# A change to a kernel

A Trainium2 kernel in raw Bass. Each change is traced through the code before it is run; then its result is given, and at the end why.

## The inputs

From the reference program:

~~~python
kernel_name = 'mk_conv_seq_d2_conv_nhwc64_r4_99efa2'
~~~

The reference program's inputs, by name, type and shape:

~~~text
x: float32 [4, 64, 64, 16]
L0_conv_g1: float32 [16]
L0_conv_b1: float32 [16]
L0_conv_g2: float32 [16]
L0_conv_b2: float32 [16]
L0_conv_w_te: float32 [16, 32]
L0_conv_b_te: float32 [32]
L0_conv_w_fc: float32 [64, 64]
L0_conv_b_fc: float32 [64]
L0_conv_w_tp: float32 [32, 16]
L0_conv_b_tp: float32 [16]
L0_conv_w_fe: float32 [16, 32]
L0_conv_b_fe: float32 [32]
L0_conv_w_dw: float32 [3, 3, 1, 32]
L0_conv_b_dw: float32 [32]
L0_conv_w_fp: float32 [32, 16]
L0_conv_b_fp: float32 [16]
L1_conv_w_hidden: float32 [16, 192]
L1_conv_w_qkv: float32 [3, 3, 192, 192]
L1_conv_w_out: float32 [64, 16]
L1_conv_ln1_scale: float32 [16]
L1_conv_ln1_bias: float32 [16]
L1_conv_ln2_scale: float32 [64]
L1_conv_ln2_bias: float32 [64]
~~~

## The kernel

This version passes the check below. Parts that the changes do not touch are left out, as marked.

~~~python
from contextlib import ExitStack
import numpy as np
import concourse.bass as bass
from concourse import mybir
F32, BF16 = mybir.dt.float32, mybir.dt.bfloat16
ACT = mybir.ActivationFunctionType
ALU = mybir.AluOpType
AX = mybir.AxisListType
P = 128
NB, S, C = 4, 64, 16
G2 = NB // 2
H0 = 32
U = S // 2 + 1
S2 = S + 2
HID = 192
CH = HID // 3
SL, NC = 32, 30
TAPS = 9
SLOTS = 8 + 2
PAD_STORES, PART_STORES, CHUNK_LOADS, FIRST_LOADS = 3, 2, 3 + 4, 3 + 1
FULL = P // C
LANES = ((2, 9, 1, 1), (9, 10, 0, 2))
GROUPS = ((0, 3 * C), (3 * C, 3 * C), (6 * C, 2 * C))
UV = U * S
EPS0, EPS1 = 1e-3, 1e-6
NX = 4
NW = S // NX
WJ = NX + 2
KW = WJ * C + WJ
WARM = 7
FPN = 96
def columns(*sizes):
    at, place = 0, {}
    for name, n in sizes:
        place[name] = (at, at + n)
        at += n
    return place, at
FIRST, NFIRST = columns(("f1a", 4 * U), ("f1b", 4 * U), ("mask", 2), ("sign", 1))
MORE, NMORE = columns(("dre", S), ("selre", S), ("selim", S), ("nselim", S), ("ev", 2 * S), ("e2", P), ("ident", P),
                      ("fq", P), ("fk", P), ("inv4", CH))
TAPC, NTAPC = columns(("rep", KW), ("onessel", KW), ("one1", KW))
MIX_BANKS = (7, 3, 4, 0, 1, 5, 6, 7, 3, 4, 0, 1, 5, 7, 3, 4, 0, 1, 5, 7)
F1_GROUPS = [(g, slice(c, min(c + n, C))) for g in range(G2) for c, n in ((0, 3), (3, 3), (6, 3), (9, 3), (12, 2), (14, 2))]
F1_VECTOR, F1_SCALAR = (4, 5, 6, 8, 10), (0, 1, 2, 3, 7, 9, 11)
SPLIT = [(d, w) for w in range(3) for d in range(3) if (d, w) != (2, 2)]
VECS = "b_te b1 g1 b_fc g2 b2 b_dw ln1_scale ln1_bias".split()
WTS, NWTS = columns(("teT", NB * C), ("te", H0), ("fc", 4 * H0), ("fc2", 4 * H0), ("vecs", len(VECS)), ("tp", 2 * C), ("fe", H0),
                    ("bfe", H0), ("dw", 3 * NX * H0), ("wfp", FPN), ("wo", 2 * C), ("b_tp", C), ("b_fp", C), ("hid", 2 * H0))
def constants():
    first, more, taps = np.zeros((P, NFIRST)), np.zeros((P, NMORE)), np.zeros((C, NTAPC))
    def put(name, a):
        for place, k in ((FIRST, first), (MORE, more), (TAPC, taps)):
            if name in place:
                lo, hi = place[name]
                k[:a.shape[0], lo:hi] = a.reshape(a.shape[0], hi - lo)
# ... lines 56 to 88 left out
    pr, pc = np.meshgrid(np.arange(8), np.arange(8), indexing="ij")
# ... lines 90 to 99 left out
    put("fq", np.tile(np.concatenate([fr, fi, fr, fi]).T, (2, 1)))
    put("fk", np.tile(np.concatenate([fr, fi, fi, fr]).T, (2, 1)))
    pair = (np.arange(32) >= len(slots))[:, None]
    put("inv4", np.concatenate([ir, np.where(pair, ii, -ir), np.where(pair, 0, ii), np.where(pair, 0, ii)]))
    put("rep", np.concatenate([np.tile(np.eye(C), (1, WJ)), np.zeros((C, WJ))], 1))
# ... lines 105 to 112 left out
def laid_out(i):
    w = np.zeros((P, NWTS), np.float32)
    def put(name, a, row=0, at=0):
        lo = WTS[name][0] + at
        w[row:row + a.shape[0], lo:lo + a.shape[1]] = a
# ... lines 118 to 120 left out
    for r in range(2):
        put("fc", i["L0_conv_w_fc"][H0 * r:H0 * r + H0], at=2 * H0 * r)
        put("fc2", i["L0_conv_w_fc"][0:H0], at=2 * H0 * r)
    copies = {"g1": 8, "b_fc": 2, "b_dw": 4, "ln1_scale": 8, "ln1_bias": 8}
    for n, v in enumerate(VECS):
        a = i[("L1_conv_" if v.startswith("ln") else "L0_conv_") + v]
        put("vecs", np.tile(a, copies.get(v, 1))[:, None], at=n)
# ... lines 128 to 147 left out
def two_blocks(nc, x, weights, wqkv, first, more, taps, ones_rows, norm2, out):
    with ExitStack() as ctx:
        def sb(name, shape, dtype=F32):
            return ctx.enter_context(nc.sbuf_tensor(name, shape, dtype))
        def sem(name):
            return ctx.enter_context(nc.semaphore(name))
        psum = ctx.enter_context(nc.psum_tensor("psum", [P, 8 * 512], F32))
        bank = [psum[:, 512 * i:512 * i + 512] for i in range(8)]
        padded = nc.dram_tensor("padded", (SLOTS, C, NB, 8 * S2), F32, kind="Internal").ap()
        parts = nc.dram_tensor("parts", (NB, 8, C, 3, 8 * S2), BF16, kind="Internal").ap()
        kf, km, kt, wt = sb("kf", [P, NFIRST]), sb("km", [P, NMORE]), sb("kt", [C, NTAPC]), sb("wt", [P, NWTS])
        def const(name, rows=P):
            for place, k in ((FIRST, kf), (MORE, km), (TAPC, kt), (WTS, wt)):
                if name in place:
                    lo, hi = place[name]
                    return k[0:min(rows, k.shape[0]), lo:hi]
        def vec(name, rows=P):
            n = WTS["vecs"][0] + VECS.index(name)
            return wt[0:rows, n:n + 1]
        xt = sb("xt", [P, G2, S, C])
        x1 = sb("x1", [P, G2, S, C])
        x2 = sb("x2", [P, G2, S, C])
# ... lines 170 to 173 left out
        spec = sb("spec", [P, 2 * UV])
        hc = spec[:, UV:2 * UV]
        tr = sb("tr", [P, G2, 2, 10, S2])
        UW = S * S2
        arena = sb("arena", [P, 4 * UW])
# ... lines 179 to 208 left out
        stat = sb("stat", [P, 2, 4, 8])
        flat = lambda a: a[:, :, :, :].rearrange("p g x c -> p (g x c)")
        spare = arena[:, UW:2 * UW]
        kh, pr = spare[:, 0:1024], spare[:, 1024:2048]
        yt = spare[:, 2048:4096].rearrange("p (i e n) -> p i e n", i=4, e=2)
        oc = flat(zp)[:, 0:3 * 512].rearrange("p (i n) -> p i n", i=3)
        oq = flat(zp)[:, 3 * 512:4 * 512]
        qkv = [a.rearrange("p (e t n) -> p e t n", e=2, t=4) for a in
               (spec[:, 0:8 * HID], spec[:, 8 * HID:16 * HID], flat(sq)[:, 0:8 * HID], flat(x1)[:, 0:8 * HID])]
        fin = flat(sq)[:, 8 * HID:8 * HID + 512].rearrange("p (i n) -> p i n", i=2)
        ot = xt
        tap_rows = zp[0:C, 1].rearrange("p x c -> p (x c)").rearrange("p (x t y) -> p x t y", x=8, t=2)
        tap_tile = zp[0:C, 0].rearrange("p x c -> p (x c)")[:, 0:8 * P].rearrange("p (i t n) -> p i t n", i=2, t=4)
        weighted_v = [[spec[:, 8 * HID * q + 512 * r:8 * HID * q + 512 * r + 512] for r in range(2)] for q in range(2)]
        spent = tile[:, :, :, :].rearrange("p i t n -> p (i t n)")
        fin_last = spent[:, 0:512].rearrange("p (i n) -> p i n", i=2)
        oq_last = spent[:, 512:1024]
        ld_x0 = [sem(f"ld_x0{h}") for h in range(2)]
        ld_x1, ld_first, ld_more, ld_taps, ld_w, ld_q, ld_ones = map(
            sem, "ld_x1 ld_first ld_more ld_taps ld_w ld_q ld_ones".split())
        ready0, zero9, tr_zero = sem("ready0"), sem("zero9"), sem("tr_zero")
# ... lines 230 to 246 left out
        tiled, qkv_mm, qkv_ev = sem("tiled"), sem("qkv_mm"), sem("qkv_ev")
        fk_mm, f_mm, k_ev, prod, o_mm = sem("fk_mm"), sem("f_mm"), sem("k_ev"), sem("prod"), sem("o_mm")
        o_summed, o_centred, o_squared, o_var, o_sd, o_norm, gated = map(sem, "o_summed o_centred o_squared o_var o_sd o_norm gated".split())
        yt_mm, yt_ev, pj_mm, pj_ev, out_add, out_st = map(sem, "yt_mm yt_ev pj_mm pj_ev out_add out_st".split())
        ld_n2, tiled9 = sem("ld_n2"), sem("tiled9")
        gv_ready, bv_ready, weighted = sem("gv_ready"), sem("bv_ready"), sem("weighted")
        block = ctx.enter_context(nc.Block())
        def spans(n):
            return slice(512 * n, min(512 * n + 512, UV))
        def planes(g):
            return sq[:, g].rearrange("p x c -> p (x c)").rearrange("p (c x) -> p c x", c=C)
        def f1_bank(j):
            return bank[(0, 1, 2, 3, 4, 5, 0, 1, 2, 3, 4, 0)[j]]
        def f1_evac(copy, j):
            g, cs = F1_GROUPS[j]
            n = cs.stop - cs.start
            src = f1_bank(j)[:, 0:4 * U * n].rearrange("p (c b u) -> p c b u", c=n, b=4)
            return copy(f1[:, :, 2 * g:2 * g + 2, :, cs].rearrange("p u b r c -> p c (b r) u"), src)
        def mix_bank(n, turn):
            return bank[MIX_BANKS[NB * n + turn]]
        def f2_bank(n):
            return bank[(0, 1, 2, 5, 6)[n]]
        def ht_rows(m):
            return range(8 * m, 8 * m + 8) if m < 3 else (range(24, 28), range(28, 31), range(31, U))[m - 3]
        def ht_bank(m):
            return bank[{3: 3, 5: 4}.get(m, 6)]
        def w_evac(copy, j):
            g, t4 = divmod(j, 4)
            src = bank[t4][0:WJ * C, :].rearrange("p (t b y) -> p t b y", t=4, b=2)
            return copy(uw[0:WJ * C, 4 * t4:4 * t4 + 4, 2 * g:2 * g + 2, 1:S + 1], src)
        def xs(h):
            return slice(S // 2 * h, S // 2 * (h + 1))
        def half_no(k, g, h):
            return 2 * (G2 * k + g) + h + 1
        def parts_ready(b):
            return b + 3 + 2 * (b // 2)
        def part_of(i, b2):
            return tr9[:, b2, i, 1:9, 1:S + 1]
        def part_store(b, s0, s1, lane, t0):
            return (parts[b, s0 - 2:s1 - 2].rearrange("s c i n -> (s c) i n"),
                    tr9[C * lane:C * (lane + s1 - s0), b % 2, :, t0:t0 + 8, :].rearrange("p i t y -> p i (t y)"))
        def left_of(g, b2):
            return xc[:, g].rearrange("p x c -> p (x c)").rearrange("p (b t y) -> p b t y", b=2, t=8)[:, b2]
        def tr_bank(g, i):
            return bank[(0, 6)[g] + i]
        def x1_bank(j):
            return bank[4 + j]
        def where(n):
            j, r = divmod(n, 4)
            w, b2 = divmod(j, 2)
            return w // 2, w % 2, b2, r // 2, r % 2
# ... lines 298 to 313 left out
        def gather_tap(copy, n):
            for h in range(2):
                a = tap_rows[:, :, h, 32 * n:32 * n + 32].rearrange("p x (t y) -> p t x y", t=4)
                o = copy(tap_tile[:, n, 2 * h:2 * h + 2].rearrange("p a (q x y) -> p (a q) x y", q=2, x=8), a)
            return o
        def unit_cols(u):
            w, p = divmod(u, 2)
            x0 = 32 * (w % 2) + 16 * p
            return w // 2, slice(x0, x0 + 16)
        def unit_after(i):
            return 2 * (i // 4) + i % 4 - 2 if i >= 0 and i % 4 >= 2 else None
        def v_of(i):
            return qkv[i % 4][:, :, :, 2 * CH:3 * CH].rearrange("p e t c -> p (e t) c")
        def o_bank(i):
            return bank[6 if i < 15 else 4]
        def conv_base(n):
            return {0: 4, 2: 6}.get(n, 0)
        def half_banks(e):
            return psum[:, 1024 * (1 - e):1024 * (2 - e)].rearrange("p (q s n) -> p q s n", q=2, s=2)
        def half_of(a, e):
            return a[:, 512 * e:512 * e + 512].rearrange("p (q n) -> p q n", q=2)
        def yt_bank(i):
            return bank[7 if i < 15 else 0]
        def unit_bank(u):
            return bank[7 if u < 7 else 1]
        def fin_of(u):
            return fin if u < 7 else fin_last
        def gd_of(j):
            g, t4 = divmod(j, 4)
            return gd[:, 4 * t4:4 * t4 + 4, 2 * g:2 * g + 2, :]
        @block.sync
        def _(sp_):
# ... lines 346 to 371 left out
            def store_parts(b):
                sp_.wait_ge(part_dve, parts_ready(b))
                for lane in LANES:
                    sp_.dma_start(*part_store(b, *lane)).then_inc(st9_dma[b], 16)
# ... lines 376 to 393 left out
            def load_tap():
                slots = padded.rearrange("s c b n -> (s c) b n")
                src = bass.AP(padded.tensor, slots[2 * C:2 * C + 1, 0, 2:2 * S2].offset, [[NB * 8 * S2, C], [C * NB * 8 * S2, 8], [1, 2 * S2 - 2]])
                sp_.wait_ge(w_mm, 8)
                sp_.dma_start(tap_rows.rearrange("p x t y -> p x (t y)")[:, :, 0:2 * S2 - 2], src).then_inc(im_first, 16)
            def load_chunk(g, th, b2):
                load_taps(2 * g + b2, 4 * th, 4 * th + 4, im_ld[b2][th])
                load_last(2 * g + b2, 4 * th, 4 * th + 4, im_ld[b2][th])
# ... lines 402 to 417 left out
            for th in range(2):
                for b2 in range(2):
                    sp_.wait_ge(tiled, 8 * th + 4 * b2 + 4)
                    sp_.wait_ge(tiled9, 8 * th + 4 * b2 + 4)
                    load_chunk(1, th, b2)
            ov = out.rearrange("(g b) y x c -> g (b y) x c", g=G2)
            for u in range(8):
                g, cols = unit_cols(u)
                sp_.wait_ge(out_add, u + 1)
                sp_.dma_start(ov[g, :, cols, :], ot[:, g, cols, :]).then_inc(out_st, 16)
            sp_.wait_ge(out_st, 16 * 8)
        @block.gpsimd
        def _(pool):
            pool.memset(eps[:, 0:1], EPS0).then_inc(ready0, 1)
            pool.memset(eps[:, 1:2], EPS1).then_inc(ready0, 1)
            pool.memset(ht[:, U:U + 8, :], 0.0).then_inc(ready0, 1)
            pool.memset(zp[:, :, 0:S2:S2 - 1, :], 0.0).then_inc(zp_zero, 1)
            pool.wait_ge(ld_first, 16)
            pool.wait_ge(ld_w, 16)
            pool.tensor_scalar(smix[:, :], const("mask"), vec("g1"), None, ALU.mult).then_inc(smix_done, 1)
            pool.memset(tr[:, :, :, :, :], 0.0).then_inc(tr_zero, 1)
            pool.memset(tr9[:, :, :, :, :], 0.0).then_inc(zero9, 1)
            def per_channel(name):
                return const(name).rearrange("p (a c) -> p a c", a=1).broadcast_to([P, S // 2, C])
            pool_links = [0]
            def pool_link(ins_):
                ins_.then_inc(pool_chain, 1)
                pool_links[0] += 1
                pool.wait_ge(pool_chain, pool_links[0])
            def split(left, a, part, signal):
                pool_link(pool.tensor_copy(part[0], a))
                pool_link(pool.tensor_tensor(left, a, part[0], ALU.subtract))
                pool_link(pool.tensor_copy(part[1], left))
                pool.tensor_tensor(part[2], left, part[1], ALU.subtract).then_inc(signal, 1)
            pool.wait_ge(w9_ready, 1)
            split(w9[:, 1, :], w9[:, 0, :], [w9s[:, i, :] for i in range(3)], w9_split)
            for g in range(G2):
                for h in range(2):
                    pool.wait_ge(centred, half_no(0, g, h))
                    pool.tensor_tensor(xt[:, g, xs(h)], xt[:, g, xs(h)], per_channel("b_tp"), ALU.add).then_inc(xb_done, 1)
            pool.wait_ge(m2_mm, 5)
            pool.memset(uw[0:WJ * C, :, :, 0:S2:S2 - 1], 0.0).then_inc(uw_zero, 1)
            for g in range(G2):
                for h in range(2):
                    pool.wait_ge(z_done, half_no(1, g, h))
                    pool.tensor_tensor(x1[:, g, xs(h)], x1[:, g, xs(h)], per_channel("b_fp"), ALU.add).then_inc(x1b_done, 1)
            def along(i):
                return ln2[:, i:i + 1, :].broadcast_to([P, 8, CH])
            pool.wait_ge(ld_n2, 16)
            def gate(i):
                y = oc[:, i % 3].rearrange("p (t c) -> p t c", t=8)
                pool.wait_ge(o_norm, i + 1)
                pool_link(pool.tensor_tensor(y, y, along(0), ALU.mult))
                pool_link(pool.tensor_tensor(y, y, along(1), ALU.add))
                pool.tensor_tensor(y, y, v_of(i), ALU.mult).then_inc(gated, 1)
            def weigh(i):
                pool.wait_ge(qkv_ev, 2 * i + 2)
                pool.wait_ge(gated, i - 1)
                for r, ready in enumerate((gv_ready, bv_ready)):
                    pool.tensor_tensor(weighted_v[i - 14][r].rearrange("p (t c) -> p t c", t=8), v_of(i), along(r), ALU.mult).then_inc(ready, 1)
            for i in range(13):
                gate(i)
            weigh(14)
            gate(13)
            weigh(15)
        @block.scalar
        def _(act):
            act.dma_start(kf[:, :], first).then_inc(ld_first, 16)
            act.dma_start(kt[:, :], taps).then_inc(ld_taps, 16)
            tables = []
            def load_table(func):
                act.activation(eps[:, 2 + len(tables):3 + len(tables)], eps[:, 0:1], func)
                tables.append(func)
            def square(k, g, halves=(0, 1)):
                for h in halves:
                    act.wait_ge(centred, half_no(k, g, h))
                    act.activation(sq[:, g, xs(h)], xc[:, g, xs(h)], ACT.Square).then_inc(squared, 1)
# ... lines 495 to 499 left out
            def part(g, i, b2):
                if i == 0:
                    act.wait_ge(zero9, 1)
                    act.wait_ge(tr_ev, 2 * g + 2)
                    if g == 1:
                        act.wait_ge(st9_dma[b2], 16 * PART_STORES)
                    act.copy(part_of(0, b2), tr[:, g, b2, 1:9, 1:S + 1]).then_inc(part_act, 1)
                else:
                    act.wait_ge(part_dve, 4 * g + b2 + 1)
                    act.copy(part_of(1, b2), left_of(g, b2)).then_inc(part_act, 1)
            def store_parts():
                act.wait_ge(part_dve, parts_ready(0))
                for lane in LANES:
                    act.dma_start(*part_store(0, *lane)).then_inc(st9_dma[0], 16)
            def gather9(n):
                chunk_landed(act, n)
                if n >= 2:
                    act.wait_ge(qkv_mm, n - 1)
                    gather_into(act.copy, tile9, ui9_pairs, 4, n).then_inc(tiled9, 1)
                else:
                    gather_tap(act.copy, n).then_inc(tiled9, 1)
# ... lines 521 to 604 left out
            def root(i):
                act.wait_ge(o_var, i + 1)
                act.activation(stat[:, i % 2, 2, :], stat[:, i % 2, 1, :], ACT.Sqrt, bias=eps[:, 1:2], scale=1.0 / CH).then_inc(o_sd, 1)
            def turned(i):
                act.wait_ge(yt_mm, i + 1)
                if i >= 4:
                    act.wait_ge(pj_mm, unit_after(i - 2 if i % 4 < 2 else i - 4) + 1)
                act.copy(yt[:, i % 4].rearrange("p e n -> p (e n)"), yt_bank(i)[:, :]).then_inc(yt_ev, 1)
            def conv_out(n):
                act.wait_ge(qkv_mm, n + 1)
                if n >= 8:
                    act.wait_ge(gated, n // 2 - 3)
                act.copy(qkv[n // 2 % 4][:, n % 2].rearrange("p (a t) c -> p a (t c)", a=2),
                         psum[:, 512 * conv_base(n):512 * conv_base(n) + 1024].rearrange("p (a n) -> p a n", a=2)[:, :, 0:2 * HID]).then_inc(qkv_ev, 1)
            def k_out(i):
                act.wait_ge(fk_mm, i + 1)
                if i >= 1:
                    act.wait_ge(prod, i)
                act.copy(kh, psum[:, 2048:3072]).then_inc(k_ev, 1)
            def k_out_half(e):
                act.wait_ge(f_mm, 16 + e)
                act.wait_ge(prod, 15)
                act.copy(half_of(kh, e), half_banks(e)[:, :, 1, :]).then_inc(k_ev, 1)
            def o_square(i):
                act.wait_ge(o_centred, i + 1)
                if 1 <= i < 15:
                    act.wait_ge(o_var, i)
                act.activation(oq if i < 15 else oq_last, oc[:, i % 3], ACT.Square).then_inc(o_squared, 1)
            def unit_out(u):
                act.wait_ge(pj_mm, u + 1)
                if 1 <= u < 7:
                    act.wait_ge(out_add, u)
                act.copy(fin_of(u)[:, 0].rearrange("p (x s y) -> p x s y", x=8, s=4),
                         unit_bank(u)[:, 0:256].rearrange("p (s x y) -> p x s y", s=4, x=8)).then_inc(pj_ev, 1)
            for s in range(16):
                if s >= 2:
# ... lines 641 to 648 left out
                if s < 15 and s != 1:
                    gather9(2 * s + 2)
                u = unit_after(s - 4)
                if u is not None:
                    unit_out(u)
                conv_out(2 * s + 1)
                if s == 1:
# ... lines 656 to 662 left out
                        part(1, s - 1, b2)
            k_out_half(0)
            k_out_half(1)
            turned(12)
            o_square(14)
            turned(13)
            o_square(15)
            root(14)
            root(15)
            turned(14)
            turned(15)
            unit_out(6)
            unit_out(7)
        @block.vector
        def _(dve):
            done = [0]
            def link(ins_):
                ins_.then_inc(chain, 1)
                done[0] += 1
                dve.wait_ge(chain, done[0])
            def bc(a):
                return a.rearrange("p (x a) -> p x a", a=1).broadcast_to([P, S // 2, C])
            def centre(g, h, src):
                link(dve.tensor_reduce(out=st[:, g, 0, xs(h)], in_=src[:, g, xs(h)], axis=AX.X, op=ALU.add))
                spread(g, h, src)
            def spread(g, h, src):
                dve.scalar_tensor_tensor(out=xc[:, g, xs(h)], in0=bc(st[:, g, 0, xs(h)]), scalar=-1.0 / C, in1=src[:, g, xs(h)],
                                         op0=ALU.mult, op1=ALU.add).then_inc(centred, 1)
            def variance(k, g, halves=(0, 1)):
                for h in halves:
                    dve.wait_ge(squared, half_no(k, g, h))
                    dve.tensor_reduce(out=st[:, g, 1, xs(h)], in_=sq[:, g, xs(h)], axis=AX.X, op=ALU.add).then_inc(var_sum, 1)
            def normalise(k, g, dst, halves=(0, 1)):
                for h in halves:
                    dve.wait_ge(sd_done, half_no(k, g, h))
                    link(dve.reciprocal(st[:, g, 3, xs(h)], st[:, g, 2, xs(h)]))
                    dve.tensor_tensor(dst[:, xs(h)], xc[:, g, xs(h)], bc(st[:, g, 3, xs(h)]), ALU.mult).then_inc(z_done, 1)
            def split(g, i, images=(0, 1)):
                dve.wait_ge(tr_mm, 2 * g + 2)
                for b2 in images:
                    dve.wait_ge(part_act, 4 * g + 2 * i + b2 + 1)
                    if i == 0:
                        dve.tensor_tensor(left_of(g, b2), tr[:, g, b2, 1:9, 1:S + 1], part_of(0, b2), ALU.subtract).then_inc(part_dve, 1)
                    else:
                        dve.tensor_tensor(part_of(2, b2), left_of(g, b2), part_of(1, b2), ALU.subtract).then_inc(part_dve, 1)
# ... lines 708 to 807 left out
                    dve.wait_ge(w_mm, 8)
                    w_evac(dve.tensor_copy, 7).then_inc(w_dve, 1)
                    split(0, 1, (1,))
            def groups(a):
                return a.rearrange("p (t c) -> p t c", t=8)
            def per_group(a):
                return a.rearrange("p (t a) -> p t a", a=1).broadcast_to([P, 8, CH])
            def product(i):
                dve.wait_ge(k_ev, i + 1)
                dve.wait_ge(f_mm, i + 1)
                if i >= 1:
                    dve.wait_ge(o_mm, i)
                dve.tensor_tensor(pr, psum[:, 1024:2048], kh, ALU.mult).then_inc(prod, 1)
            def product_half(e):
                dve.wait_ge(k_ev, 16 + e)
                dve.wait_ge(f_mm, 16 + e)
                dve.wait_ge(o_mm, 15)
                dve.tensor_tensor(half_of(pr, e), half_banks(e)[:, :, 0, :], half_of(kh, e), ALU.mult).then_inc(prod, 1)
            def o_sum(i):
                dve.wait_ge(o_mm, i + 1 if i < 15 else 17)
                dve.tensor_reduce(out=stat[:, i % 2, 0, :], in_=groups(o_bank(i)), axis=AX.X, op=ALU.add).then_inc(o_summed, 1)
            def o_centre(i):
                if i >= 3:
                    dve.wait_ge(yt_mm, i - 2)
                dve.wait_ge(o_summed, i + 1)
                dve.scalar_tensor_tensor(out=groups(oc[:, i % 3]), in0=per_group(stat[:, i % 2, 0, :]), scalar=-1.0 / CH, in1=groups(o_bank(i)),
                                         op0=ALU.mult, op1=ALU.add).then_inc(o_centred, 1)
            def o_variance(i):
                dve.wait_ge(o_squared, i + 1)
                dve.tensor_reduce(out=stat[:, i % 2, 1, :], in_=groups(oq if i < 15 else oq_last), axis=AX.X, op=ALU.add).then_inc(o_var, 1)
            def o_scale(i, signal):
                y, s = groups(oc[:, i % 3]), stat[:, i % 2]
                dve.wait_ge(o_sd, i + 1)
                link(dve.reciprocal(s[:, 3, :], s[:, 2, :]))
                dve.tensor_tensor(y, y, per_group(s[:, 3, :]), ALU.mult).then_inc(signal, 1)
            def o_weigh(i):
                y = oc[:, i % 3]
                dve.wait_ge(gv_ready, i - 13)
                link(dve.tensor_tensor(y, y, weighted_v[i - 14][0], ALU.mult))
            def finish(u):
                g, cols = unit_cols(u)
                res = lambda a: a[:, g, cols, :].rearrange("p (h x) c -> p x h c", h=2)
                dve.wait_ge(pj_ev, u + 1)
                link(dve.transpose(fin_of(u)[:, 1], fin_of(u)[:, 0]))
                dve.tensor_tensor(res(ot), fin_of(u)[:, 1].rearrange("p (x h c) -> p x h c", x=8, h=2), res(x2), ALU.add).then_inc(out_add, 1)
            for s in range(16):
                if s >= 2:
                    o_sum(s - 2)
# ... lines 856 to 865 left out
                if s == 0:
                    normalise(2, 1, xc[:, 1])
                if s >= 2:
                    o_scale(s - 2, o_norm)
                if s >= 1:
                    product(s - 1)
                if s == 1:
# ... lines 873 to 878 left out
                u = unit_after(s - 4)
                if u is not None and u < 5:
                    finish(u)
            o_sum(14)
            o_centre(14)
            product_half(0)
            product_half(1)
            o_sum(15)
            o_centre(15)
            o_variance(14)
            o_variance(15)
            o_weigh(14)
            o_scale(14, weighted)
            o_weigh(15)
            o_scale(15, weighted)
            finish(5)
            finish(6)
            finish(7)
        @block.tensor
        def _(pe):
            mm = pe.matmul
            def keep_warm(times, a, free=6, cols=512):
                for _ in range(times):
                    mm(bank[free][:, 0:cols], a[:, 0:P], a[:, 0:cols], start=True, stop=True)
# ... lines 903 to 1098 left out
            def conv(n):
                pe.wait_ge(tiled, n + 1)
                if n in (0, 2):
                    pe.wait_ge(x2_done, 6 + n)
                if n >= 3:
                    pe.wait_ge(qkv_ev, 2 if n == 3 else n)
                last_tap = (tap_tile, w9[:, 0]) if n < 2 else (tile9_bf, wc9[:, :])
                for first, stationary, moving in ((True, tile, wc[:, :]), (False, *last_tap)):
                    if not first:
                        pe.wait_ge(tiled9, n + 1)
                    for a in range(2):
                        for h in range(2):
                            last = mm(bank[conv_base(n) + a][:, HID * h:HID * h + HID], stationary[:, n % 2, 2 * h + a, :], moving,
                                      start=first and h == 0, stop=not first, skip_group_check=True)
                last.then_inc(qkv_mm, 1)
            def forward(i):
                pe.wait_ge(qkv_ev, 2 * i + 2)
                pe.wait_ge(x2_done, 8)
                if i >= 1:
                    pe.wait_ge(prod, i)
                for part, name, signal in ((1, "fk", fk_mm), (0, "fq", f_mm)):
                    for q in range(2):
                        rows = slice(64 * q, 64 * q + 64)
                        src = qkv[i % 4][rows, :, :, CH * part:CH * part + CH].rearrange("p e t c -> p (e t) c")
                        last = mm(bank[2 + 2 * part + q][:, :], const(name)[rows], src, start=True, stop=True)
                    last.then_inc(signal, 1)
            def forward_half(e):
                pe.wait_ge(qkv_ev, 31 + e)
                pe.wait_ge(prod, 15)
                for part, name in enumerate(("fq", "fk")):
                    for q in range(2):
                        rows = slice(64 * q, 64 * q + 64)
                        last = mm(half_banks(e)[:, q, part, :], const(name)[rows], qkv[3][rows, e, :, CH * part:CH * part + CH], start=True, stop=True)
                last.then_inc(f_mm, 1)
            def inverse(i):
                pe.wait_ge(prod, i + 1)
                if i == 0:
                    pe.wait_ge(tr_ev, 3)
                else:
                    pe.wait_ge(o_centred, i)
                for q in range(2):
                    last = mm(o_bank(i)[64 * q:64 * q + 64, :], const("inv4"), pr[:, 512 * q:512 * q + 512], start=True, stop=True)
                last.then_inc(o_mm, 1)
            def inverse_half(e):
                pe.wait_ge(prod, 16 + e)
                for q in range(2):
                    last = mm(o_bank(15)[64 * q:64 * q + 64, 256 * e:256 * e + 256], const("inv4"), half_of(pr, e)[:, q, :], start=True, stop=True)
                last.then_inc(o_mm, 1)
            def turn(i):
                if i == 0:
                    pe.wait_ge(tr_ev, 4)
                else:
                    pe.wait_ge(yt_ev, i)
                    if unit_after(i - 1) is not None:
                        pe.wait_ge(pj_ev, unit_after(i - 1) + 1)
                pe.wait_ge(gated, i + 1)
                for t in range(4):
                    last = pe.transpose(yt_bank(i)[:, P * t:P * t + P], oc[:, i % 3, P * t:P * t + P], const("ident"))
                last.then_inc(yt_mm, 1)
            def turn_bias(i):
                pe.wait_ge(bv_ready, i - 13)
                if i == 14:
                    pe.wait_ge(yt_ev, 14)
                for t in range(4):
                    mm(yt_bank(i)[:, P * t:P * t + P], weighted_v[i - 14][1][:, P * t:P * t + P], const("ident"),
                       start=(t == 0), stop=False, skip_group_check=True)
            def turn_weighted(i):
                pe.wait_ge(weighted, i - 13)
                for t in range(4):
                    last = mm(yt_bank(i)[:, P * t:P * t + P], oc[:, i % 3, P * t:P * t + P], const("ident"),
                              start=False, stop=True, skip_group_check=True)
                last.then_inc(yt_mm, 1)
            def unit(u):
                p = u % 2
                pe.wait_ge(yt_ev, 4 * (u // 2) + p + 3)
                if 1 <= u < 7:
                    pe.wait_ge(pj_ev, u)
                for b2 in range(2):
                    for e in range(2):
                        q = 2 * b2 + e
                        last = mm(unit_bank(u)[32 * q:32 * q + 32, 0:256], const("wo"), yt[:, 2 * b2 + p, e, :], start=True, stop=True)
                last.then_inc(pj_mm, 1)
            for s in range(16):
                conv(2 * s)
                if s >= 1:
                    forward(s - 1)
                u = unit_after(s - 4)
                if u is not None:
                    unit(u)
                if s == 1:
                    pe.wait_ge(qkv_ev, 3)
                    channel_major(1)
                conv(2 * s + 1)
                if 3 <= s < 15:
                    turn(s - 3)
                if s >= 1:
                    inverse(s - 1)
            for e in range(2):
                forward_half(e)
            turn(12)
            for e in range(2):
                inverse_half(e)
            turn(13)
            turn_bias(14)
            turn_bias(15)
            keep_warm(1, km, 3)
            turn_weighted(14)
            turn_weighted(15)
            unit(6)
            unit(7)
_INS = ['x', 'L0_conv_g1', 'L0_conv_b1', 'L0_conv_g2', 'L0_conv_b2', 'L0_conv_w_te', 'L0_conv_b_te', 'L0_conv_w_fc',
        'L0_conv_b_fc', 'L0_conv_w_tp', 'L0_conv_b_tp', 'L0_conv_w_fe', 'L0_conv_b_fe', 'L0_conv_w_dw', 'L0_conv_b_dw',
        'L0_conv_w_fp', 'L0_conv_b_fp', 'L1_conv_w_hidden', 'L1_conv_w_qkv', 'L1_conv_w_out', 'L1_conv_ln1_scale',
        'L1_conv_ln1_bias', 'L1_conv_ln2_scale', 'L1_conv_ln2_bias']
def kernel(**inputs):
# ... lines 1214 to 1220 left out
    args = [nc.dram_tensor(name, a.shape, F32, kind="ExternalInput").ap() for name, a in arrays.items()]
    out = nc.dram_tensor("out", (NB, S, S, C), F32, kind="ExternalOutput").ap()
# ... lines 1223 to 1226 left out
~~~

## The check

Each version is built for the chip and then run in the instruction-level simulator with its race detector on. The run must end, and the outputs must be finite and agree with the reference within bounds. A version can fail by a data race, a semaphore race, a deadlock, NaN or inf, wrong values, a read of memory that it has not written, or a refusal by the build. The simulator fills memory that was never written with NaN and refuses most reads of bytes that still belong to an earlier tile.

## Change 1, to the kernel above

~~~diff
--- before.py
+++ after.py
@@ -43,7 +43,7 @@
 F1_GROUPS = [(g, slice(c, min(c + n, C))) for g in range(G2) for c, n in ((0, 3), (3, 3), (6, 3), (9, 3), (12, 2), (14, 2))]
 F1_VECTOR, F1_SCALAR = (4, 5, 6, 8, 10), (0, 1, 2, 3, 7, 9, 11)
 SPLIT = [(d, w) for w in range(3) for d in range(3) if (d, w) != (2, 2)]
-VECS = "b_te b1 g1 b_fc g2 b2 b_dw ln1_scale ln1_bias".split()
+VECS = "b_te b1 g1 b_fc g2 b2 b_dw ln1_scale ln1_bias ln2_scale ln2_bias".split()
 WTS, NWTS = columns(("teT", NB * C), ("te", H0), ("fc", 4 * H0), ("fc2", 4 * H0), ("vecs", len(VECS)), ("tp", 2 * C), ("fe", H0),
                     ("bfe", H0), ("dw", 3 * NX * H0), ("wfp", FPN), ("wo", 2 * C), ("b_tp", C), ("b_fp", C), ("hid", 2 * H0))
 def constants():
@@ -121,7 +121,7 @@
     for r in range(2):
         put("fc", i["L0_conv_w_fc"][H0 * r:H0 * r + H0], at=2 * H0 * r)
         put("fc2", i["L0_conv_w_fc"][0:H0], at=2 * H0 * r)
-    copies = {"g1": 8, "b_fc": 2, "b_dw": 4, "ln1_scale": 8, "ln1_bias": 8}
+    copies = {"g1": 8, "b_fc": 2, "b_dw": 4, "ln1_scale": 8, "ln1_bias": 8, "ln2_scale": 2, "ln2_bias": 2}
     for n, v in enumerate(VECS):
         a = i[("L1_conv_" if v.startswith("ln") else "L0_conv_") + v]
         put("vecs", np.tile(a, copies.get(v, 1))[:, None], at=n)
@@ -219,10 +219,11 @@
         ot = xt
         tap_rows = zp[0:C, 1].rearrange("p x c -> p (x c)").rearrange("p (x t y) -> p x t y", x=8, t=2)
         tap_tile = zp[0:C, 0].rearrange("p x c -> p (x c)")[:, 0:8 * P].rearrange("p (i t n) -> p i t n", i=2, t=4)
-        weighted_v = [[spec[:, 8 * HID * q + 512 * r:8 * HID * q + 512 * r + 512] for r in range(2)] for q in range(2)]
         spent = tile[:, :, :, :].rearrange("p i t n -> p (i t n)")
-        fin_last = spent[:, 0:512].rearrange("p (i n) -> p i n", i=2)
+        fin_last = [spent[:, 512 * i:512 * i + 512].rearrange("p (i n) -> p i n", i=2) for i in range(2)]
         oq_last = spent[:, 512:1024]
+        pr_last = arena[:, 0:1024]
+        v_turned = kh.rearrange("p (i e n) -> p i e n", i=2, e=2)
         ld_x0 = [sem(f"ld_x0{h}") for h in range(2)]
         ld_x1, ld_first, ld_more, ld_taps, ld_w, ld_q, ld_ones = map(
             sem, "ld_x1 ld_first ld_more ld_taps ld_w ld_q ld_ones".split())
@@ -247,9 +248,10 @@
         tiled, qkv_mm, qkv_ev = sem("tiled"), sem("qkv_mm"), sem("qkv_ev")
         fk_mm, f_mm, k_ev, prod, o_mm = sem("fk_mm"), sem("f_mm"), sem("k_ev"), sem("prod"), sem("o_mm")
         o_summed, o_centred, o_squared, o_var, o_sd, o_norm, gated = map(sem, "o_summed o_centred o_squared o_var o_sd o_norm gated".split())
-        yt_mm, yt_ev, pj_mm, pj_ev, out_add, out_st = map(sem, "yt_mm yt_ev pj_mm pj_ev out_add out_st".split())
+        yt_mm, yt_ev, pj_mm, pj_ev, turned_out, out_add, out_st = map(sem, "yt_mm yt_ev pj_mm pj_ev turned_out out_add out_st".split())
         ld_n2, tiled9 = sem("ld_n2"), sem("tiled9")
-        gv_ready, bv_ready, weighted = sem("gv_ready"), sem("bv_ready"), sem("weighted")
+        weighed, weighted = sem("weighed"), sem("weighted")
+        vt_mm, vt_ev, last_mm, last_ev = map(sem, "vt_mm vt_ev last_mm last_ev".split())
         block = ctx.enter_context(nc.Block())
         def spans(n):
             return slice(512 * n, min(512 * n + 512, UV))
@@ -324,20 +326,30 @@
             return 2 * (i // 4) + i % 4 - 2 if i >= 0 and i % 4 >= 2 else None
         def v_of(i):
             return qkv[i % 4][:, :, :, 2 * CH:3 * CH].rearrange("p e t c -> p (e t) c")
+        def groups(a):
+            return a.rearrange("p (t c) -> p t c", t=8)
         def o_bank(i):
-            return bank[6 if i < 15 else 4]
+            return bank[6]
+        def o_half(e):
+            return bank[2 + e][:, 0:256]
         def conv_base(n):
             return {0: 4, 2: 6}.get(n, 0)
         def half_banks(e):
-            return psum[:, 1024 * (1 - e):1024 * (2 - e)].rearrange("p (q s n) -> p q s n", q=2, s=2)
+            return psum[:, 2048 * (1 - e):2048 * (1 - e) + 1024].rearrange("p (q s n) -> p q s n", q=2, s=2)
         def half_of(a, e):
             return a[:, 512 * e:512 * e + 512].rearrange("p (q n) -> p q n", q=2)
         def yt_bank(i):
-            return bank[7 if i < 15 else 0]
+            return bank[6 if i == 13 else 7]
         def unit_bank(u):
-            return bank[7 if u < 7 else 1]
+            return bank[7 if u < 5 else (4, 5, 6)[u - 5]]
         def fin_of(u):
-            return fin if u < 7 else fin_last
+            return fin if u < 6 else fin_last[u - 6]
+        def quarter(a, e):
+            return a[:, 256 * e:256 * e + 256]
+        def add_residual(engine, u):
+            g, cols = unit_cols(u)
+            res = lambda a: a[:, g, cols, :].rearrange("p (h x) c -> p x h c", h=2)
+            engine.tensor_tensor(res(ot), fin_of(u)[:, 1].rearrange("p (x h c) -> p x h c", x=8, h=2), res(x2), ALU.add).then_inc(out_add, 1)
         def gd_of(j):
             g, t4 = divmod(j, 4)
             return gd[:, 4 * t4:4 * t4 + 4, 2 * g:2 * g + 2, :]
@@ -470,16 +482,19 @@
                 pool_link(pool.tensor_tensor(y, y, along(0), ALU.mult))
                 pool_link(pool.tensor_tensor(y, y, along(1), ALU.add))
                 pool.tensor_tensor(y, y, v_of(i), ALU.mult).then_inc(gated, 1)
-            def weigh(i):
-                pool.wait_ge(qkv_ev, 2 * i + 2)
-                pool.wait_ge(gated, i - 1)
-                for r, ready in enumerate((gv_ready, bv_ready)):
-                    pool.tensor_tensor(weighted_v[i - 14][r].rearrange("p (t c) -> p t c", t=8), v_of(i), along(r), ALU.mult).then_inc(ready, 1)
-            for i in range(13):
+            for i in range(14):
                 gate(i)
-            weigh(14)
-            gate(13)
-            weigh(15)
+            pool.wait_ge(qkv_ev, 30)
+            pool.wait_ge(o_squared, 15)
+            pool.tensor_tensor(groups(oc[:, 2]), groups(oc[:, 2]), v_of(14), ALU.mult).then_inc(weighed, 1)
+            pool.wait_ge(qkv_ev, 32)
+            for e in range(2):
+                y = groups(oc[:, 0])[:, 4 * e:4 * e + 4]
+                pool.wait_ge(o_squared, 16 + e)
+                pool.tensor_tensor(y, y, v_of(15)[:, 4 * e:4 * e + 4], ALU.mult).then_inc(weighed, 1)
+            for u in (5, 6):
+                pool.wait_ge(turned_out, u + 1)
+                add_residual(pool, u)
         @block.scalar
         def _(act):
             act.dma_start(kf[:, :], first).then_inc(ld_first, 16)
@@ -627,12 +642,15 @@
                 act.copy(half_of(kh, e), half_banks(e)[:, :, 1, :]).then_inc(k_ev, 1)
             def o_square(i):
                 act.wait_ge(o_centred, i + 1)
-                if 1 <= i < 15:
+                if i >= 1:
                     act.wait_ge(o_var, i)
-                act.activation(oq if i < 15 else oq_last, oc[:, i % 3], ACT.Square).then_inc(o_squared, 1)
+                act.activation(oq, oc[:, i % 3], ACT.Square).then_inc(o_squared, 1)
+            def o_square_half(e):
+                act.wait_ge(o_centred, 16 + e)
+                act.activation(quarter(oq_last, e), quarter(oc[:, 0], e), ACT.Square).then_inc(o_squared, 1)
             def unit_out(u):
                 act.wait_ge(pj_mm, u + 1)
-                if 1 <= u < 7:
+                if 1 <= u < 6:
                     act.wait_ge(out_add, u)
                 act.copy(fin_of(u)[:, 0].rearrange("p (x s y) -> p x s y", x=8, s=4),
                          unit_bank(u)[:, 0:256].rearrange("p (s x y) -> p x s y", s=4, x=8)).then_inc(pj_ev, 1)
@@ -649,7 +667,7 @@
                 if s < 15 and s != 1:
                     gather9(2 * s + 2)
                 u = unit_after(s - 4)
-                if u is not None:
+                if u is not None and u < 5:
                     unit_out(u)
                 conv_out(2 * s + 1)
                 if s == 1:
@@ -663,14 +681,16 @@
                         part(1, s - 1, b2)
             k_out_half(0)
             k_out_half(1)
+            o_square(14)
             turned(12)
-            o_square(14)
+            o_square_half(0)
+            o_square_half(1)
             turned(13)
-            o_square(15)
             root(14)
             root(15)
-            turned(14)
-            turned(15)
+            act.wait_ge(vt_mm, 2)
+            act.activation(kh, psum[:, 0:1024], ACT.Copy, scale=vec("ln2_bias")).then_inc(vt_ev, 1)
+            unit_out(5)
             unit_out(6)
             unit_out(7)
         @block.vector
@@ -808,8 +828,6 @@
                     dve.wait_ge(w_mm, 8)
                     w_evac(dve.tensor_copy, 7).then_inc(w_dve, 1)
                     split(0, 1, (1,))
-            def groups(a):
-                return a.rearrange("p (t c) -> p t c", t=8)
             def per_group(a):
                 return a.rearrange("p (t a) -> p t a", a=1).broadcast_to([P, 8, CH])
             def product(i):
@@ -821,10 +839,9 @@
             def product_half(e):
                 dve.wait_ge(k_ev, 16 + e)
                 dve.wait_ge(f_mm, 16 + e)
-                dve.wait_ge(o_mm, 15)
-                dve.tensor_tensor(half_of(pr, e), half_banks(e)[:, :, 0, :], half_of(kh, e), ALU.mult).then_inc(prod, 1)
+                dve.tensor_tensor(half_of(pr_last, e), half_banks(e)[:, :, 0, :], half_of(kh, e), ALU.mult).then_inc(prod, 1)
             def o_sum(i):
-                dve.wait_ge(o_mm, i + 1 if i < 15 else 17)
+                dve.wait_ge(o_mm, i + 1)
                 dve.tensor_reduce(out=stat[:, i % 2, 0, :], in_=groups(o_bank(i)), axis=AX.X, op=ALU.add).then_inc(o_summed, 1)
             def o_centre(i):
                 if i >= 3:
@@ -832,24 +849,41 @@
                 dve.wait_ge(o_summed, i + 1)
                 dve.scalar_tensor_tensor(out=groups(oc[:, i % 3]), in0=per_group(stat[:, i % 2, 0, :]), scalar=-1.0 / CH, in1=groups(o_bank(i)),
                                          op0=ALU.mult, op1=ALU.add).then_inc(o_centred, 1)
+            def o_centre_half(e):
+                src, total = o_half(e).rearrange("p (t c) -> p t c", t=4), stat[:, 1, 0, 4 * e:4 * e + 4]
+                dve.wait_ge(o_mm, 16 + e)
+                dve.tensor_reduce(out=total, in_=src, axis=AX.X, op=ALU.add).then_inc(o_summed, 1)
+                dve.wait_ge(yt_mm, 13)
+                dve.wait_ge(o_summed, 16 + e)
+                dve.scalar_tensor_tensor(out=groups(oc[:, 0])[:, 4 * e:4 * e + 4], scalar=-1.0 / CH, in1=src, op0=ALU.mult, op1=ALU.add,
+                                         in0=total.rearrange("p (t a) -> p t a", a=1).broadcast_to([P, 4, CH])).then_inc(o_centred, 1)
             def o_variance(i):
-                dve.wait_ge(o_squared, i + 1)
+                dve.wait_ge(o_squared, i + 1 if i < 15 else 17)
                 dve.tensor_reduce(out=stat[:, i % 2, 1, :], in_=groups(oq if i < 15 else oq_last), axis=AX.X, op=ALU.add).then_inc(o_var, 1)
-            def o_scale(i, signal):
+            def o_scale(i):
                 y, s = groups(oc[:, i % 3]), stat[:, i % 2]
                 dve.wait_ge(o_sd, i + 1)
                 link(dve.reciprocal(s[:, 3, :], s[:, 2, :]))
-                dve.tensor_tensor(y, y, per_group(s[:, 3, :]), ALU.mult).then_inc(signal, 1)
-            def o_weigh(i):
-                y = oc[:, i % 3]
-                dve.wait_ge(gv_ready, i - 13)
-                link(dve.tensor_tensor(y, y, weighted_v[i - 14][0], ALU.mult))
+                dve.tensor_tensor(y, y, per_group(s[:, 3, :]), ALU.mult).then_inc(o_norm, 1)
+            def o_scale_last(i, pieces):
+                y, s = groups(oc[:, i % 3]), stat[:, i % 2]
+                dve.wait_ge(o_sd, i + 1)
+                link(dve.reciprocal(s[:, 3, :], s[:, 2, :]))
+                for n, gs in enumerate(pieces):
+                    dve.wait_ge(weighed, i - 13 + n)
+                    dve.tensor_tensor(y[:, gs], y[:, gs], per_group(s[:, 3, :])[:, gs], ALU.mult).then_inc(weighted, 1)
+            def out_turn(u):
+                dve.wait_ge(pj_ev, u + 1)
+                dve.transpose(fin_of(u)[:, 1], fin_of(u)[:, 0]).then_inc(turned_out, 1)
             def finish(u):
-                g, cols = unit_cols(u)
-                res = lambda a: a[:, g, cols, :].rearrange("p (h x) c -> p x h c", h=2)
-                dve.wait_ge(pj_ev, u + 1)
-                link(dve.transpose(fin_of(u)[:, 1], fin_of(u)[:, 0]))
-                dve.tensor_tensor(res(ot), fin_of(u)[:, 1].rearrange("p (x h c) -> p x h c", x=8, h=2), res(x2), ALU.add).then_inc(out_add, 1)
+                out_turn(u)
+                dve.wait_ge(turned_out, u + 1)
+                add_residual(dve, u)
+            def turned_last(i, src, e, n):
+                dve.wait_ge(last_mm, n)
+                dve.wait_ge(vt_ev, 1)
+                dve.scalar_tensor_tensor(out=yt[:, i % 4, e, :], in0=src, scalar=vec("ln2_scale"), in1=v_turned[:, i - 14, e, :],
+                                         op0=ALU.mult, op1=ALU.add).then_inc(last_ev, 1)
             for s in range(16):
                 if s >= 2:
                     o_sum(s - 2)
@@ -866,7 +900,7 @@
                 if s == 0:
                     normalise(2, 1, xc[:, 1])
                 if s >= 2:
-                    o_scale(s - 2, o_norm)
+                    o_scale(s - 2)
                 if s >= 1:
                     product(s - 1)
                 if s == 1:
@@ -879,20 +913,22 @@
                 u = unit_after(s - 4)
                 if u is not None and u < 5:
                     finish(u)
+            product_half(0)
             o_sum(14)
             o_centre(14)
-            product_half(0)
             product_half(1)
-            o_sum(15)
-            o_centre(15)
+            o_centre_half(0)
+            o_centre_half(1)
             o_variance(14)
             o_variance(15)
-            o_weigh(14)
-            o_scale(14, weighted)
-            o_weigh(15)
-            o_scale(15, weighted)
-            finish(5)
-            finish(6)
+            o_scale_last(14, (slice(0, 8),))
+            o_scale_last(15, (slice(0, 4), slice(4, 8)))
+            for e in range(2):
+                turned_last(14, bank[7][:, 256 * e:256 * e + 256], e, 1)
+            for e in range(2):
+                turned_last(15, bank[2 + e][:, 0:256], e, 2 + e)
+            out_turn(5)
+            out_turn(6)
             finish(7)
         @block.tensor
         def _(pe):
@@ -1124,7 +1160,8 @@
                     last.then_inc(signal, 1)
             def forward_half(e):
                 pe.wait_ge(qkv_ev, 31 + e)
-                pe.wait_ge(prod, 15)
+                if e == 0:
+                    pe.wait_ge(k_ev, 15)
                 for part, name in enumerate(("fq", "fk")):
                     for q in range(2):
                         rows = slice(64 * q, 64 * q + 64)
@@ -1142,48 +1179,59 @@
             def inverse_half(e):
                 pe.wait_ge(prod, 16 + e)
                 for q in range(2):
-                    last = mm(o_bank(15)[64 * q:64 * q + 64, 256 * e:256 * e + 256], const("inv4"), half_of(pr, e)[:, q, :], start=True, stop=True)
+                    last = mm(o_half(e)[64 * q:64 * q + 64], const("inv4"), half_of(pr_last, e)[:, q, :], start=True, stop=True)
                 last.then_inc(o_mm, 1)
             def turn(i):
                 if i == 0:
                     pe.wait_ge(tr_ev, 4)
                 else:
-                    pe.wait_ge(yt_ev, i)
-                    if unit_after(i - 1) is not None:
+                    pe.wait_ge(yt_ev, min(i, 12))
+                    if i == 13:
+                        pe.wait_ge(o_centred, 15)
+                    elif i < 12 and unit_after(i - 1) is not None:
                         pe.wait_ge(pj_ev, unit_after(i - 1) + 1)
                 pe.wait_ge(gated, i + 1)
                 for t in range(4):
                     last = pe.transpose(yt_bank(i)[:, P * t:P * t + P], oc[:, i % 3, P * t:P * t + P], const("ident"))
                 last.then_inc(yt_mm, 1)
-            def turn_bias(i):
-                pe.wait_ge(bv_ready, i - 13)
+            def turn_v(i):
                 if i == 14:
-                    pe.wait_ge(yt_ev, 14)
-                for t in range(4):
-                    mm(yt_bank(i)[:, P * t:P * t + P], weighted_v[i - 14][1][:, P * t:P * t + P], const("ident"),
-                       start=(t == 0), stop=False, skip_group_check=True)
-            def turn_weighted(i):
-                pe.wait_ge(weighted, i - 13)
-                for t in range(4):
-                    last = mm(yt_bank(i)[:, P * t:P * t + P], oc[:, i % 3, P * t:P * t + P], const("ident"),
-                              start=False, stop=True, skip_group_check=True)
-                last.then_inc(yt_mm, 1)
+                    pe.wait_ge(prod, 17)
+                for j in range(8):
+                    t, h = divmod(j, 2)
+                    last = mm(bank[i - 14][64 * h:64 * h + 64, P * t:P * t + P], qkv[i % 4][:, j // 4, j % 4, 2 * CH:3 * CH], const("ident"),
+                              start=True, stop=True)
+                last.then_inc(vt_mm, 1)
+            def turn_last(i, ts, to, n):
+                pe.wait_ge(weighted, n)
+                for t in ts:
+                    last = pe.transpose(to[:, P * (t - ts[0]):P * (t - ts[0]) + P], oc[:, i % 3, P * t:P * t + P], const("ident"))
+                last.then_inc(last_mm, 1)
             def unit(u):
                 p = u % 2
                 pe.wait_ge(yt_ev, 4 * (u // 2) + p + 3)
-                if 1 <= u < 7:
+                if 1 <= u < 5:
                     pe.wait_ge(pj_ev, u)
                 for b2 in range(2):
                     for e in range(2):
                         q = 2 * b2 + e
                         last = mm(unit_bank(u)[32 * q:32 * q + 32, 0:256], const("wo"), yt[:, 2 * b2 + p, e, :], start=True, stop=True)
                 last.then_inc(pj_mm, 1)
+            def unit_first(u):
+                pe.wait_ge(yt_ev, 7 + u)
+                for e in range(2):
+                    mm(unit_bank(u)[32 * e:32 * e + 32, 0:256], const("wo"), yt[:, u - 6, e, :], start=True, stop=True)
+            def unit_last(u):
+                pe.wait_ge(last_ev, 2 * u - 10)
+                for e in range(2):
+                    last = mm(unit_bank(u)[64 + 32 * e:64 + 32 * e + 32, 0:256], const("wo"), yt[:, u - 4, e, :], start=True, stop=True)
+                last.then_inc(pj_mm, 1)
             for s in range(16):
                 conv(2 * s)
                 if s >= 1:
                     forward(s - 1)
                 u = unit_after(s - 4)
-                if u is not None:
+                if u is not None and u < 5:
                     unit(u)
                 if s == 1:
                     pe.wait_ge(qkv_ev, 3)
@@ -1191,21 +1239,24 @@
                 conv(2 * s + 1)
                 if 3 <= s < 15:
                     turn(s - 3)
-                if s >= 1:
+                if 1 <= s < 15:
                     inverse(s - 1)
-            for e in range(2):
-                forward_half(e)
+            forward_half(0)
+            inverse(14)
+            forward_half(1)
+            inverse_half(0)
             turn(12)
-            for e in range(2):
-                inverse_half(e)
+            inverse_half(1)
+            unit(5)
             turn(13)
-            turn_bias(14)
-            turn_bias(15)
-            keep_warm(1, km, 3)
-            turn_weighted(14)
-            turn_weighted(15)
-            unit(6)
-            unit(7)
+            turn_v(14)
+            turn_v(15)
+            turn_last(14, (0, 1, 2, 3), bank[7], 1)
+            turn_last(15, (0, 1), bank[2], 2)
+            turn_last(15, (2, 3), bank[3], 3)
+            for u in (6, 7):
+                unit_first(u)
+                unit_last(u)
 _INS = ['x', 'L0_conv_g1', 'L0_conv_b1', 'L0_conv_g2', 'L0_conv_b2', 'L0_conv_w_te', 'L0_conv_b_te', 'L0_conv_w_fc',
         'L0_conv_b_fc', 'L0_conv_w_tp', 'L0_conv_b_tp', 'L0_conv_w_fe', 'L0_conv_b_fe', 'L0_conv_w_dw', 'L0_conv_b_dw',
         'L0_conv_w_fp', 'L0_conv_b_fp', 'L1_conv_w_hidden', 'L1_conv_w_qkv', 'L1_conv_w_out', 'L1_conv_ln1_scale',
~~~

### Trace

1. Hunks in order.
- `VECS`/`copies`: two more columns in `vecs` (`ln2_scale`, `ln2_bias`, tiled twice).
- Views: `weighted_v` goes; `fin_last` becomes two halves of `spent`; `pr_last = arena[:, 0:1024]`; `v_turned` views `kh`.
- Semaphores: `turned_out`, `weighed`, `vt_mm`, `vt_ev`, `last_mm`, `last_ev` added; `gv_ready`, `bv_ready` gone.
- Banks: `half_banks(0)` is 4,5 and `half_banks(1)` is 0,1; `o_half(e)` is 2+e; `yt_bank(13)` is 6; `unit_bank` of 5, 6, 7 is 4, 5, 6.
- Pool: products with v for 14 and 15, then `add_residual` for units 5 and 6.
- Scalar: `o_square_half`, reordered tail, scaled copy into `kh`, `unit_out(5)` moved to the tail.
- Vector: halves of 15, `o_scale_last`, `turned_last`, `out_turn`, with `finish(7)` last.
- Tensor: reordered tail, `turn_v`, `turn_last`, `unit_first`, `unit_last`.

2. New constants. 64 values tiled twice give 128 rows. A transposed column block t holds groups 2t and 2t+1, so partition = 64h + c, which matches the tiling. The column growth is 8 bytes per partition. The bodies of `laid_out` and `kernel` are partly left out.

3. Half transforms. Does `forward_half(0)` overwrite banks 4,5 too early? It waits `k_ev` 15, so `k_out(14)` has read them. `forward_half(1)` waits `qkv_ev` 32, so `conv_out(31)` has emptied banks 0,1. `f_mm` stands at 15 after `forward(14)`, so 16 and 17 are the halves. `k_out_half(e)` reads, then `k_ev` 16+e lets `product_half(e)` read the same banks, so those two readers do not collide.

4. `pr_last`. `arena[:, 0:1024]` lies before `spare`, which starts at UW = 4224. Its other views are left out. The first write needs `k_ev` 16, hence `f_mm` 16, hence PE past `conv(31)`, which waits `tiled` and `tiled9` at 32. All image gathers are over by then. It is written before `inverse_half` reads it, through `prod` 16+e. The dropped `o_mm` 15 wait protected `pr`, which the halves no longer write.

5. Inverse of the last half-images. `inverse(14)` waits `prod` 15 and `o_centred` 14, then writes bank 6. `inverse_half(0)` writes bank 2 after `prod` 16, later than `product(14)` reading banks 2,3. Counts: `o_mm` 15, then 16, 17, as `o_centre_half` expects. It also waits `yt_mm` 13, which is `turn(12)`, the last reader of `oc` slot 0. `o_summed` 16+e and `o_centred` 16+e follow from 15 before them. Its operands are one SBUF and one PSUM, which is legal for VectorE.

6. Is there a cycle in the tail? Vector runs `product_half(0)`, `o_sum(14)`, `o_centre(14)`, `product_half(1)`; PE runs `forward_half(0)`, `inverse(14)`, `forward_half(1)`, `inverse_half(0)`, `turn(12)`, `inverse_half(1)`. `turn(12)` needs `gated` 13, from `o_norm` 13, issued at s = 14. Scalar's `o_square(14)` needs `o_centred` 15 and `o_var` 14, from the loop (that call is left out). No mutual wait appears.

7. Turns and units. `turn(12)` waits `yt_ev` 12; unit 4's use of bank 7 ended at `pj_ev` 5, awaited in `turn(11)`. `unit(5)` writes bank 4 after `prod` 17. `turn(13)` writes bank 6 after `o_centred` 15. `turned(13)` overwrites `yt` slot 1 after `pj_mm` 6, which is `unit(5)`. `unit_first(7)` reuses bank 6 after `yt_ev` 14.

8. Bank 7 under `turn_last(14)`: does anything order it after `turned(12)` reads? It waits `weighted` 1, from `o_scale_last(14)`, after `o_sd` 15, from `root(14)`, issued on Scalar after `turned(12)` and `turned(13)`. The link rests on ScalarE's order: the Trainium skill's PSUM page calls its queue strict FIFO. That is thinner than a direct `yt_ev` 13 wait, but it holds if Scalar instructions finish in order.

9. `turn_v`. It waits `prod` 17, so banks 0,1 are read out. Output 64 rows by 128, lhsT 128×64 from `qkv`, rhs `ident`: legal. Each `start=True` clears only bits, and nothing accumulates. The scaled copy into `kh` follows `vt_mm` 2, after both product halves read `kh`.

10. Values. Pool multiplies centred 14 by v after `o_squared` 15, and 15 in quarters after 16 and 17. `weighed` 1, 2, 3 match `o_scale_last`. Then scale times the turned product plus the turned v times bias equals the old expression. `fin_last[1]` shares columns with `oq_last`; `unit_out(7)` needs `pj_mm` 8, thus `last_ev` 4, after `o_variance(15)` read it.

11. Residuals and stores. `add_residual` ends with `.then_inc(out_add, 1)`. Before, Vector alone raised `out_add`. Now units 0 to 4 raise it from Vector (value 5), units 5 and 6 from Pool, unit 7 from Vector through `finish(7)`. SP does `sp_.wait_ge(out_add, u + 1)` then stores unit u.

Does anything hold unit 7's add behind Pool's? Vector issues `out_turn(5)`, `out_turn(6)`, `finish(7)`. The last waits `pj_ev` 8 and `turned_out` 8. `pj_ev` 8 comes from `unit_out(7)`, whose `out_add` guard is now `1 <= u < 6`, so it skips that wait. Pool waits `turned_out` 6 and 7 and signals only `out_add`. No semaphore runs from Pool's adds to Vector's.

12. Run the counts. From 5, Pool's unit 5 may give 6, then Vector's unit 7 may give 7 while Pool is still adding unit 6. SP's wait for 7 then passes and stores unit 6's columns of `ot` unfinished. If both Pool adds lag, value 6 itself can be unit 7's increment. The GPSIMD page of the Trainium skill puts a two-input elementwise op at about twice VectorE's time, so the late Pool add is not far-fetched. Waits 6 and 7 can each be met by different increments. This survives every printed line.

13. Another `out_add` waiter: `unit_out(5)` waits 5, before any Pool increment, since Pool needs `turned_out` 6, which follows `unit_out(5)`. That one is safe.

14. Ranking. The structural fault is `out_add` raised by two unordered engines with SP waiting on intermediate values; the same defect also permits a data race on `ot`, but the ambiguous wait is its root. Bank 7 in step 8 is a lesser doubt. The forecast is a semaphore race at the stores of units 5 and 6.

Verdict before the run: it fails with a semaphore race (chance of passing: 10 in 100).

### Result

The version failed with a semaphore race.

~~~text
SemaphoreRace: DVE (I-1572) increments semaphore 203:out_add from 7 to 8 and is not ordered after SP (I-211)'s wait for it >= 6, which can be met by Pool (I-348) (incremented it to 6) and also by this update: on hardware the wait may pass after either.
~~~

## Trying a fix

Steps 11 and 12 found it: DVE I-1572 is unit 7's add, Pool I-348 unit 5's, SP I-211 the wait for `out_add` >= 6. `finish(7)` must follow both Pool adds; a wait there mends stores 5 and 6 together and leaves the adds on Pool.

~~~diff
--- before.py
+++ after.py
@@ -879,4 +879,6 @@
                 out_turn(u)
                 dve.wait_ge(turned_out, u + 1)
+                if u == 7:
+                    dve.wait_ge(out_add, 7)
                 add_residual(dve, u)
             def turned_last(i, src, e, n):
~~~

Value 7 needs both Pool adds, so Vector's increment to 8 follows every increment that the waits for 6 and 7 count. Pool's adds need `turned_out` 6 and 7, raised before the new wait, so no cycle forms. Pool's first increment already follows 5 through `unit_out(5)`. The reported instruction is near the end of Vector's stream, so little is left to hide; wrong values from the rebuilt tail are the remaining risk. Chance of passing: 90 in 100.

The patched version passed the check.

The run confirms that the wait for 7 removes the reported race and deadlocks nothing; the patched version was not run on a chip. The patch cures the fault: stores of units 5 and 6 can no longer be released by unit 7. It gives up the overlap of Vector's last add with Pool's two adds, though they write other columns of `ot`. A separate semaphore for Pool, with SP's waits recounted, would keep that overlap.

## Why change 1 failed

For a wait for at least a count, an increment that the wait did not count is safe if ordered after the wait or after the increments that it counted, and races if after neither and the wait can also be met by it. The message states this rule in part. Before the change Vector alone raised `out_add`, in program order.

A chip could be harmed: by the code, SP's `dma_start` of unit 5 or 6 could read `ot` before Pool wrote it, since the engines synchronise only through semaphores, as the Trainium skill's architecture page says. No chip run shows it.

The trace in hindsight. The forecast was right, and steps 11 and 12 decided it. The ambiguity of the wait for 7, which step 12 also derives, was not reported.

In step 4 the order "The first write needs `k_ev` 16, hence `f_mm` 16, hence PE past `conv(31)`" holds, but "All image gathers are over by then" rests on views and functions left out. Step 10 is loose in "in quarters": Pool takes 15 in two halves, `4 * e:4 * e + 4` of its eight groups.

Steps 2 and 6 also rested on left-out lines. Step 8's doubt about bank 7 is a chain through Scalar's order; the patched version keeps it and passed the simulator, which settles nothing about a chip.

To carry over. When part of a stream of work moves to a second engine, check every semaphore that its helper increments. If waits use intermediate values and an increment that a wait does not count, but by which it can also be met, is ordered neither after that wait nor after the increments that it counts, either add a wait that orders it, at the price of some overlap, or give each engine its own semaphore and recount the waits.
